# A change to a kernel

A Trainium2 kernel in raw Bass. Each change is traced through the code before it is run; then its result is given, and at the end why.

## The inputs

From the reference program:

~~~python
kernel_name = 'mk_adaln_d1_jaxref_r4_3e44fa'
_drawn_inputs = setup_inputs
def setup_inputs(seed: int=0):
    np.random.seed(seed)
    _w = jnp.asarray
    def _L0_attn_setup():
        import jax, jax.numpy as jnp
        import numpy as np
        DIM = 256
        HEADS = 16
        HEAD_DIM = DIM // HEADS
        ROPE_BASE = 500000.0
        SCALE = HEAD_DIM ** (-0.5)
        def _rope_cos_sin(T, dtype=jnp.float32):
            inv_freq = 1.0 / ROPE_BASE ** (jnp.arange(0, HEAD_DIM, 2, dtype=jnp.float32) / HEAD_DIM)
            t = jnp.arange(T, dtype=jnp.float32)
            freqs = t[:, None] * inv_freq[None, :]
            emb = jnp.concatenate([freqs, freqs], axis=-1)
            return (jnp.cos(emb).astype(dtype), jnp.sin(emb).astype(dtype))
        def _rotate_half(x):
            x1, x2 = jnp.split(x, 2, axis=-1)
            return jnp.concatenate([-x2, x1], axis=-1)
        def _apply_rope(x, cos, sin):
            return x * cos + _rotate_half(x) * sin
        key = jax.random.key(seed)
        k1, k2, k3 = jax.random.split(key, 3)
        B, T = (4, 1024)
        x = jax.random.normal(k1, (B, T, DIM), dtype=jnp.float32)
        W_qkv = jax.random.normal(k2, (DIM, 3 * DIM), dtype=jnp.float32) * DIM ** (-0.5)
        W_out = jax.random.normal(k3, (DIM, DIM), dtype=jnp.float32) * DIM ** (-0.5)
        return {'x': x, 'W_qkv': W_qkv, 'W_out': W_out}
    _L0_attn_in = _L0_attn_setup()
    def _L0_ffn_setup():
        import jax, jax.numpy as jnp
        import numpy as np
        E = 8
        K = 2
        CF = 1.25
        key = jax.random.key(seed)
        kx, kr, kg, ku, kd = jax.random.split(key, 5)
        D, F = (256, 1024)
        x = jax.random.normal(kx, (4, 512, D), dtype=jnp.float32)
        router_w = 0.02 * jax.random.normal(kr, (E, D), dtype=jnp.float32)
        wg = jax.random.normal(kg, (E, D, F), dtype=jnp.float32) / np.sqrt(D)
        wu = jax.random.normal(ku, (E, D, F), dtype=jnp.float32) / np.sqrt(D)
        wd = jax.random.normal(kd, (E, F, D), dtype=jnp.float32) / np.sqrt(F)
        return {'x': x, 'router_w': router_w, 'wg': wg, 'wu': wu, 'wd': wd}
    _L0_ffn_in = _L0_ffn_setup()
    _L0_c = _w((lambda *s: np.random.randn(*s).astype(np.float32) * 0.05)(2, 256))
    _L0_wmod = _w((lambda *s: np.random.randn(*s).astype(np.float32) * 0.05)(256, 6 * 256) * 256 ** (-0.5))
    _d = {'L0_attn_x': _L0_attn_in['x'], 'L0_attn_W_qkv': _L0_attn_in['W_qkv'], 'L0_attn_W_out': _L0_attn_in['W_out'], 'L0_ffn_router_w': _L0_ffn_in['router_w'], 'L0_ffn_wg': _L0_ffn_in['wg'], 'L0_ffn_wu': _L0_ffn_in['wu'], 'L0_ffn_wd': _L0_ffn_in['wd'], 'L0_c': _L0_c, 'L0_wmod': _L0_wmod}
    _x0 = _d['L0_attn_x']
    _d['L0_attn_x'] = jax.random.normal(jax.random.fold_in(jax.random.key(seed), 1), (2, 2048, 256), dtype=_x0.dtype)
    del _x0
    return _d
def setup_inputs(seed=0):
    import zlib
    import numpy as np
    out = dict(_drawn_inputs(seed))
    spreads = {}
    factors = {'L0_attn_W_qkv': 7.195, 'L0_attn_W_out': 6.558}
    for name, (base, spread) in spreads.items():
        noise = np.random.default_rng([zlib.crc32(name.encode()), seed]).standard_normal(out[name].shape)
        drawn = base * np.exp(spread * noise) if base else spread * noise
        out[name] = jnp.asarray(drawn.astype(out[name].dtype))
    for name, factor in factors.items():
        out[name] = (out[name] * factor).astype(out[name].dtype)
    return out
~~~

## The kernel

This version passes the check below. Parts that the changes do not touch are left out, as marked.

~~~python
from contextlib import ExitStack
import concourse.bass as bass
from concourse import mybir
P = 128
F32, F32R = mybir.dt.float32, mybir.dt.float32r
BF16, I32, U32 = mybir.dt.bfloat16, mybir.dt.int32, mybir.dt.uint32
ALU = mybir.AluOpType
ACT = mybir.ActivationFunctionType
AX = mybir.AxisListType.X
AXY = mybir.AxisListType.XY
B, T, D = 2, 2048, 256
H, HD = 16, 16
HALF = HD // 2
N = B * T
NT = N // P
TB = NT // B
KC = D // P
HC = H // KC
E, TOPK, F = 8, 2, 1024
CAP = int(1.25 * N / E)
CT = CAP // P
ROW_GROUPS = ((0, 1), (2,), (3, 4))
XG = len(ROW_GROUPS)
FC = F // P
HCAP = CAP // 2
PARTS = ((0, 3), (3, CT))
WIDE = 3 * P
LAST = CT - 3
WEIGHT_LOADS = 2 * KC + 1
WU = 5 * P + P
LAG = TB + 2
GATE_STEP = 5
Q_SCALE = float(HD) ** -0.5
LN_EPS, DEN_EPS, TOPW_EPS, GATE_MIN = 1e-5, 1e-6, 1e-6, 0.25
TOP_BIT = 29
PLACES = ((0, 1), (1, E))
GROUPS = ((0, TB), (TB, NT - 8), (NT - 8, NT))
CHOICE = 9
DIGITS = (TOP_BIT + 1) // 2
HIGH = 8
LOW_BITS = 2 * (DIGITS - HIGH)
NV = 2
XF = 4
ROWS = 32
ROW_BITS = 5
BLOCKS = CAP // ROWS
Q = P // ROWS
BAND = NV * BLOCKS
class Step:
    def __init__(self, k, j, rep):
        self.k, self.j, self.rep = k, j, rep
    def t(self, off):
        return self.k * 2 + (self.j + off)
    def par(self, off):
        return (self.j + off) % 2
    def half(self, off):
        return self.k + (self.j + off) // 2
def wait(eng, sem, value):
    if isinstance(value, int) and value <= 0:
        return
    assert isinstance(value, int) or bass.sinput_min_value(value) > 0
    eng.wait_ge(sem, value)
def wait_apart(eng, sem, value, apart):
    wait(eng, sem, value)
    eng.sem_inc(apart, 1)
def steps(eng, emit, segments):
    for lo, hi, looped in segments:
        if looped:
            with eng.Fori(lo // 2, hi // 2) as k:
                emit(Step(k, 0, lo))
                emit(Step(k, 1, lo + 1))
        else:
            for s in range(lo, hi):
                emit(Step(s // 2, s % 2, s))
ATT = [(-3, NT + TB + 7, False)]
def spared(s):
    return 2 <= s.rep < TB
FIRST_CHOICE = NT + 4
SECOND_CHOICE = NT + LAG - 6
EX_STEPS = (FIRST_CHOICE + 1, SECOND_CHOICE + 1)
def alone(s):
    return s.rep >= NT + 2
def stages(s):
    r = s.rep
    u = r - LAG
    on = lambda t: 0 <= t < NT
    return dict(xload=on(r + 4), stats=on(r + 3), norm=on(r + 2), trh=on(r + 1), qkv=on(r), feat=on(r - 1), kv=on(r - 2), qstore=on(r - 3),
                qload=on(u + 1), xrload=on(u), att=on(u), proj=on(u - 1), scale2=on(u - 2), second=on(u - 3),
                trx2=on(u - 2), logit=on(u - 3), h2st=on(u - 4))
def build_program(nc, x, w_qkv, w_out, router, wg, wu, wd, c, wmod, rope, consts, out):
    xt = x.rearrange("b (n p) d -> (b n) p d", p=P)
    out_rows = out.rearrange("b t d -> (b t) d")
    out_t = out_rows.rearrange("(n p) d -> n p d", p=P)
    h2_rows = nc.dram_tensor("h2_rows", (N, 2 * D + E), F32, kind="Internal").ap()
    h2_t = h2_rows[:, 0:D].rearrange("(n p) d -> n p d", p=P)
    gate_t = h2_rows[:, D:2 * D].rearrange("(b n p) d -> b p n d", b=B, p=P)
    w_t = h2_rows[:, 2 * D:].rearrange("(n p) e -> p n e", p=P)
    q_store = nc.dram_tensor("q_store", (NT, P, D), F32, kind="Internal").ap()
    mod_store = nc.dram_tensor("mod_store", (B, 4, D), F32, kind="Internal").ap()
    with ExitStack() as ctx:
        def sb(name, shape, dt=F32):
            return ctx.enter_context(nc.sbuf_tensor(name, shape, dt))
        def sem(name):
            return ctx.enter_context(nc.semaphore(name))
        bank = [ctx.enter_context(nc.psum_tensor(f"bank{i}", [P, 512], F32)) for i in range(8)]
        const_sb = sb("const_sb", [P, 3 * P + HC + E])
        ident = const_sb[:, 0:P]
        blk = const_sb[:, P:2 * P + HC]
        sel_e = const_sb[:, 2 * P + HC:2 * P + HC + E]
        same_f = const_sb[:, 2 * P + HC + E:]
        same_e = sb("same_e", [P, P], BF16)
        own_q, same_r = sb("own_q", [P, Q], BF16), sb("same_r", [P, P], BF16)
# ... lines 113 to 115 left out
        before, zeros_b = sb("before", [P, P], BF16), sb("zeros_b", [P, P], BF16)
# ... lines 117 to 161 left out
        facts = sb("facts", [P, NT, NV, BLOCKS], BF16)
        g_idx = [sb(f"g_idx{i}", [P, CT], I32) for i in range(2)]
        s_idx = [sb(f"s_idx{i}", [P, CT], I32) for i in range(2)]
        w_slot = [sb(f"w_slot{i}", [P, CT]) for i in range(2)]
        w_raw = sb("w_raw", [P, FC, WU])
        w_h, w_l = sb("w_h", [P, FC, WU], F32R), sb("w_l", [P, FC, WU], F32R)
        own = ExitStack()
        def sa(name, shape, dt=F32):
            return own.enter_context(nc.sbuf_tensor(name, shape, dt))
# ... lines 171 to 208 left out
        pre = sb("pre", [P, 2, E, NT])
        xg = [sb(f"xg{i}", [P, CT, 2 * D + E]) for i in range(2)]
        xT_h = [sb(f"xT_h{i}", [P, KC, CAP], F32R) for i in range(2)]
        xT_l = [sb(f"xT_l{i}", [P, KC, CAP], F32R) for i in range(2)]
# ... lines 213 to 215 left out
        hid_l = [sb(f"hid_l{i}", [P, CAP], F32R) for i in range(2)]
        yo = sb("yo", [P, CT, D])
        qk_ps = bank[0][:, :]
        v_ps = bank[1][:, 0:D]
# ... lines 220 to 223 left out
        def lg_ps(s, t):
            return bank[t % 2][:, 0:E] if alone(s) else bank[2][:, KC * (P + HC):KC * (P + HC) + E]
# ... lines 226 to 232 left out
        def kept_at(j):
            return (j // 2) % 2 * LAST * P if j >= FC else 0
        def last_y(a):
            return (bank[4][:, 0:D], bank[4][:, D:2 * D], bank[5][:, 0:D], bank[6][:, 0:D], bank[7][:, 0:D])[a]
# ... lines 237 to 248 left out
        tr_q, qT_d, kv_d, kvb_d, kvb_link = (sem(n) for n in ("tr_q", "qT_d", "kv_d", "kvb_d", "kvb_link"))
        o_d, dmax, drec, att_d = sem("o_d"), sem("dmax"), sem("drec"), sem("att_d")
        tr_o, oT_d, y_d, x2_d = sem("tr_o"), sem("oT_d"), sem("y_d"), sem("x2_d")
        bn2, ag2, stat2, pow2, scale2 = (sem(n) for n in ("bn2", "ag2", "stat2", "pow2", "scale2"))
        norm2, pm2, h2_d = sem("norm2"), sem("pm2"), sem("h2_d")
        tr_x2, x2T_d, lg_d, lgc = sem("tr_x2"), sem("x2T_d"), sem("lg_d"), sem("lgc")
        max_d, pick_d, choice_d, ex_d = sem("max_d"), sem("pick_d"), sem("choice_d"), sem("ex_d")
        row_d, colr_d, colr_z, sumr_d, router_d = (sem(n) for n in ("row_d", "colr_d", "colr_z", "sumr_d", "router_d"))
        r_dve, r_act, r_pe = sem("r_dve"), sem("r_act"), sem("r_pe")
        cnt_d, cnta_d, tot_d, won_d, cand_d, val_d = (sem(n) for n in ("cnt_d", "cnta_d", "tot_d", "won_d", "cand_d", "val_d"))
        pre_d = sem("pre_d")
        in_d, tn_d, ri_d = sem("in_d"), sem("tn_d"), sem("ri_d")
        band_d, diag_d, place_d, spot_d = (sem(n) for n in ("band_d", "diag_d", "place_d", "spot_d"))
        facts_d, look_d, idx_d = (sem(n) for n in ("facts_d", "look_d", "idx_d"))
        raw_a, raw_b, sp_h, sp_l = (sem(n) for n in ("raw_a", "raw_b", "sp_h", "sp_l"))
        ga_d = [sem(f"ga_d{g}") for g in range(XG)]
        trx_d, xh_d, xl_d = sem("trx_d"), sem("xh_d"), sem("xl_d")
        gu_d, silu_d, hid_d, hh_d, hl_d, dn_d = (sem(n) for n in ("gu_d", "silu_d", "hid_d", "hh_d", "hl_d", "dn_d"))
        y_tile, y_last, ws_d = sem("y_tile"), sem("y_last"), sem("ws_d")
        st_gate, st_w, ym_d, sc_d = sem("st_gate"), sem("st_w"), sem("ym_d"), sem("sc_d")
        apart = sem("apart")
        wm = wmod.rearrange("(c p) n -> p c n", p=P)
        wq = w_qkv.rearrange("(c p) n -> p c n", p=P)
        block = ctx.enter_context(nc.Block())
        @block.sync
        def _(sp):
            sp.dma_start(c_sb[:, :], c).then_inc(ld_c, 16)
            sp.dma_start(x_in[0][:, :], xt[0]).then_inc(ld_x[0], 16)
            sp.dma_start(x_in[1][:, :], xt[1]).then_inc(ld_x[1], 16)
            rope_t = rope.rearrange("(n p) d -> p n d", p=P)
            sp.dma_start(rope_sb[:, 0:2, :], rope_t[:, 0:2, :]).then_inc(ld_const, 16)
            def load_weights(e, lo, done, parts=range(WEIGHT_LOADS)):
                hi = lo + FC // 2
                for part in parts:
                    if part < 2 * KC:
                        w, at, k = (wg, wu)[part // KC], (0, 2 * P)[part // KC], part % KC
                        src = w[e, k * P:(k + 1) * P, :].rearrange("p (f n) -> p f n", n=P)[:, lo:hi, :]
                        dst = w_raw[:, lo:hi, at + k * P:at + (k + 1) * P]
                    else:
                        src = wd[e].rearrange("(f p) n -> p f n", p=P)[:, lo:hi, :]
                        dst = w_raw[:, lo:hi, 4 * P:]
                    sp.dma_start(dst, src).then_inc(done, 16)
            def step(s):
# ... lines 292 to 301 left out
                if on["h2st"]:
                    o = -LAG - 4
                    wait(sp, h2_d, s.t(o + 1))
                    sp.dma_start(h2_t[s.t(o)], h2[s.par(o)][:, :]).then_inc(st_h2[s.par(o)], 16)
                if on["scale2"]:
                    o = -LAG - 2
# ... lines 308 to 341 left out
            for b in range(B):
                sp.dma_start(gate_t[b], mod_all[:, b, 3, :].unsqueeze(1).to_broadcast([P, TB, D])).then_inc(st_gate, 16)
            sp.wait_ge(r_dve, 3)
            sp.dma_start(w_t, wgt[:, :, :]).then_inc(st_w, 16)
            sp.wait_ge(sp_h, 4)
            sp.wait_ge(sp_l, 4)
            sp.wait_ge(trx_d, XG)
            load_weights(1, 0, raw_a)
            def expert(e, last):
                if last >= 1:
                    return
                wait(sp, sp_h, e * FC + FC)
                wait(sp, sp_l, e * FC + FC)
                wait(sp, trx_d, (e + 1) * XG + 1)
                load_weights(e + 1, FC // 2, raw_b)
                if last == 0:
                    wait(sp, sp_h, e * FC + FC + FC // 2)
                    wait(sp, sp_l, e * FC + FC + FC // 2)
                    load_weights(e + 2, 0, raw_a)
# ... lines 361 to 363 left out
            expert(E - 2, 0.5)
            sp.wait_ge(sc_d, E * CT * 16 + 16)
        @block.gpsimd
        def _(pool):
# ... lines 368 to 438 left out
                if on["qkv"]:
                    wait(pool, rope_m, s.t(1))
                    wait(pool, feat_d, s.t(-1))
                    nc.gpsimd.tensor_tensor(rot[s.par(0)][:, :], rot_a[:, :], rot_b[:, :], ALU.add).then_inc(rope_d, 1)
                if s.rep == 2:
                    pool.dma_start(pad[:, :], rope[0:1, 0:HALF]).then_inc(sc_d, 16)
                if s.rep == 4:
                    pool.wait_ge(pe_pre, 3)
                    nc.gpsimd.memset(reset[:, :, :], 1.0).then_inc(plink_s, 1)
                    pool.wait_ge(plink_s, 14)
                    nc.gpsimd.memset(reset[:, :, 0:1], 0.0).then_inc(plink_s, 1)
            steps(pool, step, ATT)
            def gather(e, par):
                for a in range(CT):
                    nc.gpsimd.indirect_dma_start(
                        out=xg[par][:, a, :], out_offset=None, in_=h2_rows,
                        in_offset=bass.IndirectOffsetOnAxis(ap=g_idx[par][:, a:a + 1], axis=0))\
                        .then_inc(ga_d[next(g for g, t in enumerate(ROW_GROUPS) if a in t)], 16)
            def scatter(e, par):
                wait_apart(pool, sc_d, e * CT * 16 + 16, apart)
                for a in range(CT):
                    wait_apart(pool, ym_d, e * CT + a + 1, apart)
                    nc.gpsimd.indirect_dma_start(
                        out=out_rows, out_offset=bass.IndirectOffsetOnAxis(ap=s_idx[par][:, a:a + 1], axis=0),
                        in_=yo[:, a, :], in_offset=None, compute_op=ALU.add).then_inc(sc_d, 16)
            for i in range(2):
                pool.wait_ge(st_h2[i], NT // 2 * 16)
            for i in range(3):
                pool.wait_ge(st_x2[i], len(range(i, NT, 3)) * 16)
            pool.wait_ge(st_gate, B * 16)
            pool.wait_ge(st_w, 16)
            pool.wait_ge(idx_d, 1)
            gather(0, 0)
            pool.wait_ge(idx_d, 2)
            gather(1, 1)
            def expert(e, par):
                wait_apart(pool, ym_d, e * CT, apart)
                wait_apart(pool, idx_d, e + 2, apart)
                gather(e + 1, 1 - par)
                scatter(e - 1, 1 - par)
# ... lines 479 to 484 left out
        def _(act):
# ... lines 486 to 493 left out
            def exp_logits(g):
                lo, hi = GROUPS[g]
                act.wait_ge(r_act, g + 1)
                nc.scalar.activation(ex[:, lo:hi, :], over[:, lo:hi, :], ACT.Exp).then_inc(ex_d, 1)
            def copy_v(s):
                wait(act, qkv_done, s.t(1))
                wait(act, kv_d, s.t(-1))
                if s.rep < 2:
                    act.wait_ge(plink_s, 6)
                nc.scalar.copy(vx[s.par(0)][:, :, 0:P], v_ps.rearrange("p (c n) -> p c n", c=KC)).then_inc(v_done, 1)
# ... lines 504 to 552 left out
                def copy_x2(o):
                    wait(act, tr_x2, s.t(o + 1))
                    wait(act, lg_d, s.t(o))
                    nc.scalar.copy(x2T[:, :], x2T_ps).then_inc(x2T_d, 1)
# ... lines 557 to 582 left out
            def split_high(e, f, count, implied=False):
                raw = raw_a if f < FC // 2 else raw_b
                wait(act, raw, (e + 1) * WEIGHT_LOADS * 16)
                if not implied:
                    wait(act, dn_d, count - FC + 1)
                nc.scalar.copy(w_h[:, f, :], w_raw[:, f, :]).then_inc(sp_h, 1)
            for f in range(FC - 2):
                split_high(0, f, f)
            def x_high(e, par, g, bk=7):
                at, n = ROW_GROUPS[g][0] * P, len(ROW_GROUPS[g]) * P
                wait(act, trx_d, e * XG + g + 1)
                nc.scalar.copy(xT_h[par][:, :, at:at + n],
                               bank[bk][:, 0:2 * n].rearrange("p (c n) -> p c n", c=KC)).then_inc(xh_d, 1)
            def opening_silu(j):
                act.wait_ge(gu_d, j + 1)
                if j >= 2:
                    act.wait_ge(hid_d, j - 1)
                nc.scalar.activation(act_g[j % 2][:, 0:HCAP], bank[2 * (j % 2)][:, 0:HCAP], ACT.Silu).then_inc(silu_d, 1)
            def opening_high(j):
                f, h = j % 2, j // 2
                act.wait_ge(hid_d, j + 1)
                nc.scalar.copy(hid_h[f][:, h * HCAP:(h + 1) * HCAP], hid[f][:, 0:HCAP]).then_inc(hh_d, 1)
# ... lines 605 to 617 left out
            def expert(e, par, first=False):
                xf = XF
                for f in range(2 if first else 0, FC):
                    for h in range(2):
                        i = e * 2 * FC + 2 * f + h
                        wait(act, gu_d, i + 1)
                        wait(act, hid_d, i - 1)
                        nc.scalar.activation(act_g[h][:, 0:HCAP], bank[2 * h][:, 0:HCAP], ACT.Silu).then_inc(silu_d, 1)
                        wait(act, hid_d, i + 1)
                        wait(act, dn_d, e * FC + f - 1)
                        nc.scalar.copy(hid_h[f % 2][:, h * HCAP:(h + 1) * HCAP], hid[h][:, 0:HCAP]).then_inc(hh_d, 1)
                    if xf <= f < xf + XG:
                        x_high(e + 1, 1 - par, f - xf)
                    if f < 2:
                        split_high(e, FC - 2 + f, e * FC + FC - 2 + f, implied=True)
                    else:
                        split_high(e + 1, f - 2, e * FC + FC + f - 2)
# ... lines 635 to 653 left out
        def _(dve):
            chain = [0]
            def link(ins):
                chain[0] += 1
                ins.then_inc(link_s, 1)
                dve.wait_ge(link_s, chain[0])
            V = nc.vector
            dve.wait_ge(pe_pre, 1)
            V.tensor_copy(cT[:, :, :], bank[0][:, 0:KC * B].rearrange("p (c b) -> p c b", c=KC)).then_inc(dve_pre, 1)
            def mod_cols():
                dve.wait_ge(pe_pre, 2)
                V.tensor_copy(mod_col[:, 0, :, :], bank[1][:, 0:KC * B].rearrange("p (c b) -> p c b", c=KC))\
                    .then_inc(dve_pre, 1)
                V.tensor_scalar(mod_col[:, 1, :, :], bank[1][:, KC * B:2 * KC * B].rearrange("p (c b) -> p c b", c=KC),
                                1.0, None, ALU.add).then_inc(dve_pre, 1)
            def w_low(i):
                sl = slice(i * D, (i + 1) * D)
                dve.wait_ge(act_pre, 2 + i)
                return V.tensor_tensor(wqkv_l[:, :, sl], wqkv_sb[:, :, sl], wqkv_h[:, :, sl].bitcast(F32), ALU.subtract)
            def mod_rows(part):
                g_ps = (row_ps[0][:, 0:D], row_ps[1][:, D:])
                if part == 0:
                    dve.wait_ge(pe_pre, 3)
                    V.tensor_copy(routerT[:, :, :], bank[6][:, 0:KC * E].rearrange("p (c e) -> p c e", c=KC))
                    V.tensor_copy(mod_row[:, 1, :], row_ps[0][:, D:]).then_inc(row_d, 1)
                    V.tensor_scalar(mod_row[:, 2, :], row_ps[1][:, 0:D], 1.0, None, ALU.add).then_inc(row_d, 1)
                    dve.wait_ge(ld_blk, 16)
                    V.tensor_copy(same_e[:, :], same_f)
                    V.tensor_scalar(same_n[:, :], same_f, -0.5, None, ALU.mult)
                    return
                i = (part - 1) % 2
# ... lines 685 to 695 left out
            def router_products():
                dve.wait_ge(colr_d, 1)
                V.tensor_tensor(col_r[:, :, :, :], routerT[:, :, :].unsqueeze(2).to_broadcast([P, KC, 2 * B, E]),
                                colr_ps.unsqueeze(3).to_broadcast([P, KC, 2 * B, E]), ALU.mult).then_inc(colr_z, 1)
            def router_centred():
                dve.wait_ge(sumr_d, 1)
                V.scalar_tensor_tensor(router_c[:, :, :], sumr_ps[:, 0:B * E].unsqueeze(1).to_broadcast([P, KC, B * E]), -1.0 / D,
                                       col_r[:, :, 0:B, :].rearrange("p k j e -> p k (j e)"), ALU.mult, ALU.add)\
                    .then_inc(router_d, 1)
                V.tensor_copy(router_0[:, :], sumr_ps[:, B * E:]).then_inc(router_d, 1)
            def gate_wout(b):
                dve.wait_ge(ld_ga, B * 16)
                V.tensor_tensor(wout_g[b][:, :, :], wout_sb[:, :, :],
                                mod_all[:, b, 0, :].unsqueeze(1).to_broadcast([P, KC, D]), ALU.mult).then_inc(dve_pre, 1)
            def variance(st, mv, bn, ag, count):
                wait_apart(dve, bn, count, apart)
                V.bn_aggr(mv[:, :], st[:, :]).then_inc(ag, 1)
            def finish_stats(mv, nm, ve, ag, done, count):
                dve.wait_ge(ag, count)
                V.tensor_scalar(nm[:, :], mv[:, 0:1], -1.0, None, ALU.mult)
                V.tensor_scalar(ve[:, :], mv[:, 1:2], LN_EPS, None, ALU.add).then_inc(done, 1)
            def first_stats(s):
                wait(dve, ld_x[s.par(3)], (s.half(3) + 1) * 16)
                V.bn_stats(st1[:, :], x_in[s.par(3)][:, :]).then_inc(bn1, 1)
            def variance2(s, o):
                variance(st2, mv2, bn2, ag2, s.t(o + 1))
                wait(dve, scale2, s.t(o - 1))
                finish_stats(mv2, nm2[s.par(o)], ve2[s.par(o)], ag2, stat2, s.t(o + 1))
            def between(s):
                return stages(s)["qkv"] and stages(s)["scale2"]
            TT, RED = V.tensor_tensor, V.tensor_reduce
            def state(b):
                dve.wait_ge(kv_d, (b + 1) * TB)
                V.tensor_tensor(kvb[b][:, :, 0:P], kv_ps[:, :, 0:P],
                                blk[:, 0:P].unsqueeze(1).to_broadcast([P, KC, P]), ALU.mult)
                V.tensor_tensor(kvb[b][:, :, P:], kv_ps[:, :, P:P + 1].to_broadcast([P, KC, HC]),
                                blk[:, P:].unsqueeze(1).to_broadcast([P, KC, HC]), ALU.mult).then_inc(kvb_d, 1)
            def finish_logits(s):
                t = s.t(-LAG - 3)
                b = t // TB
                dve.wait_ge(lg_d, t + 1)
                dve.wait_ge(pow2, t + 1)
                V.scalar_tensor_tensor(logits[:, t, :], lg_ps(s, t), rs2[:, t:t + 1], router_0[:, b * E:(b + 1) * E],
                                       ALU.mult, ALU.add).then_inc(lgc, 1)
            def pick_values(t):
                dve.wait_ge(lgc, t + 1)
                V.max(ranked[:, t, :], logits[:, t, :]).then_inc(max_d, 1)
            def pick_places(t):
                dve.wait_ge(max_d, t + 1)
                V.max_index(place_of[:, t, :], ranked[:, t, :], logits[:, t, :]).then_inc(pick_d, 1)
# ... lines 746 to 781 left out
            def step(s):
# ... lines 783 to 833 left out
                if on["att"]:
                    o = -LAG
                    wait(dve, o_d, s.t(o + 1))
                    V.tensor_scalar(den_m[:, :, :], o_ps[:, :, P:], DEN_EPS, None, ALU.max).then_inc(dmax, 1)
                    if on["logit"]:
                        finish_logits(s)
# ... lines 840 to 913 left out
            bits = bank[0][:, 0:2 * P].bitcast(I32)
            link(V.tensor_scalar(valI[:, :], bits, LOW_BITS, None, ALU.arith_shift_right))
            V.tensor_copy(val[:, :], valI[:, :]).then_inc(val_d, 1)
            dve.wait_ge(val_d, 1)
            def count_round(n):
                limits = first_cand[:, n // HIGH, :] if n in (0, HIGH) else cand[:, :]
                for d in range(2):
                    ins = V.tensor_scalar(hit[:, d, :], val[:, :], limits[:, d:d + 1], 0.0, ALU.is_ge,
                                          ALU.add, accum_out=cnt[:, d:d + 1])
                ins.then_inc(cnt_d, 1)
                V.tensor_tensor(below[:, :], limits, drop[:, n, :], ALU.subtract)
            def settle_round(n, out):
                dve.wait_ge(tot_d, n + 1)
                V.scalar_tensor_tensor(beats[:, :], bank[1][:, 0:3], float(CAP), unit[:, n:n + 1].to_broadcast([P, 3]),
                                       ALU.is_ge, ALU.mult, accum_out=won[:, :]).then_inc(won_d, 1)
                dve.wait_ge(won_d, n + 1)
                w = out.shape[1]
                V.tensor_scalar(out, below[:, 0:w], won[:, 0:1], None, ALU.add).then_inc(cand_d, 1)
                dve.wait_ge(cand_d, n + 1)
            for n in range(HIGH):
                count_round(n)
                if n == 0:
                    link(V.tensor_scalar(restI[:, :], bits, (1 << LOW_BITS) - 1, None, ALU.bitwise_and))
                if n == 1:
                    V.tensor_copy(rest_v[:, :], restI[:, :])
# ... lines 939 to 942 left out
            for n in range(HIGH, DIGITS):
                count_round(n)
                if n == HIGH:
                    link(V.tensor_copy(thr_h[:, :], cand[:, 0:1]))
                    link(V.tensor_scalar(thr_h[:, :], thr_h[:, :], LOW_BITS, None, ALU.logical_shift_left))
                settle_round(n, cand[:, :] if n < DIGITS - 1 else thr_l[:, :])
            link(TT(thr_l[:, :], thr_l[:, :], thr_h[:, :], ALU.bitwise_or))
            V.tensor_scalar(thr_sel[:, :], sel_e[:, :], thr_l[:, 0:1].bitcast(F32), None, ALU.mult).then_inc(r_dve, 1)
            dve.wait_ge(r_pe, 2)
            link(V.tensor_copy(thr_b[:, :], bank[2][:, 0:E]))
            dve.wait_ge(plink_s, 15)
            def place_masks(part):
                lo, hi = PLACES[part]
                tb = thr_b[:, lo:hi].unsqueeze(1).to_broadcast([P, NT, hi - lo])
                for k, op in enumerate((ALU.is_gt, ALU.is_equal)):
                    ins = TT(mask2[:, k, lo:hi, :].rearrange("p e n -> p n e"), wgt[:, :, lo:hi], tb, op)
                ins.then_inc(r_dve, 1)
            def place_counts(part):
# ... lines 961 to 968 left out
                link(ins)
                V.tensor_scalar(above[:, lo:hi], run[:, 0, lo:hi, NT - 1], 1.0, None, ALU.add)
                V.scalar_tensor_tensor(flat(pre[:, 0, lo:hi, :]), flat(run[:, 0, lo:hi, :]), 1.0, rel[0], ALU.add, ALU.add)
                TT(flat(pre[:, 1, lo:hi, :]), flat(run[:, 1, lo:hi, :]), rel[1], ALU.add).then_inc(pre_d, 1)
            def place_slots(part):
                lo, hi = PLACES[part]
                dve.wait_ge(pre_d, part + 1)
                above_b = above[:, lo:hi].unsqueeze(2).to_broadcast([P, hi - lo, NT])
                p0, p1 = pre[:, 0, lo:hi, :], pre[:, 1, lo:hi, :]
                link(TT(p1, p1, above_b, ALU.add))
                TT(p0, p0, mask2[:, 0, lo:hi, :], ALU.mult)
                link(TT(p1, p1, mask2[:, 1, lo:hi, :], ALU.mult))
                link(V.scalar_tensor_tensor(slot[:, lo:hi, :], p0, -1.0, p1, ALU.add, ALU.add))
            place_masks(0)
            place_counts(0)
            place_slots(0)
            def describe_blocks(e):
                sl = slot[:, e, :]
                V.tensor_scalar(block_no[:, :], sl, ROW_BITS, None, ALU.arith_shift_right).then_inc(tn_d, 1)
                dve.wait_ge(tn_d, e + 1)
                TT(in_block[:, :, :], block_no[:, :].unsqueeze(2).to_broadcast([P, NT, BLOCKS]),
                   block_id[:, :].unsqueeze(1).to_broadcast([P, NT, BLOCKS]), ALU.is_equal).then_inc(in_d, 1)
                V.scalar_tensor_tensor(row_in[:, :], block_no[:, :], -float(ROWS), sl, ALU.mult, ALU.add).then_inc(ri_d, 1)
            def describe_facts(e, part):
                sl = slice(part * NT // 2, (part + 1) * NT // 2)
                if part == 0:
                    wait(dve, look_d, e)
                    dve.wait_ge(in_d, e + 1)
                TT(facts[:, sl, :, :], vals[:, sl, :].unsqueeze(3).to_broadcast([P, NT // 2, NV, BLOCKS]),
                   in_block[:, sl, :].unsqueeze(2).to_broadcast([P, NT // 2, NV, BLOCKS]), ALU.mult)
            def describe_rows(e, part):
                if part == 0:
                    dve.wait_ge(ri_d, e + 1)
                sl = slice(part * NT // 2, (part + 1) * NT // 2)
                TT(onehot[:, sl, :], iota_s[:, 0:ROWS].unsqueeze(1).to_broadcast([P, NT // 2, ROWS]),
                   row_in[:, sl].unsqueeze(2).to_broadcast([P, NT // 2, ROWS]), ALU.is_equal).then_inc(facts_d, 1)
            def describe(e):
                describe_blocks(e)
                for part in range(2):
                    describe_facts(e, part)
                    describe_rows(e, part)
            def find_diagonal(e):
                dve.wait_ge(look_d, e + 1)
                TT(band[:, :, :], bank[7][:, 0:Q * BAND].rearrange("p (q n) -> p q n", q=Q),
                   own_q[:, :].unsqueeze(2).to_broadcast([P, Q, BAND]), ALU.mult).then_inc(band_d, 1)
                dve.wait_ge(band_d, e + 1)
                with nc.allow_low_precision(reason="seven bits of each row number are whole and exact"):
                    RED(diag[:, :], band[:, :, :].rearrange("p q n -> p n q"), AX, ALU.add).then_inc(diag_d, 1)
            def find_tokens(e, par):
                dve.wait_ge(place_d, e + 1)
                TT(spot[:, :].rearrange("p (m q) -> p m q", q=Q),
                   bank[7][:, Q * BAND:(Q + 1) * BAND].rearrange("p (m q) -> p m q", q=Q),
                   own_q[:, :].unsqueeze(1).to_broadcast([P, BAND // Q, Q]), ALU.mult).then_inc(spot_d, 1)
                dve.wait_ge(spot_d, e + 1)
                with nc.allow_low_precision(reason="row numbers under 4096 are whole and exact"):
                    RED(g_idx[par][:, :], spot[:, :].rearrange("p (v a q) -> p a v q", v=NV, q=Q), AXY, ALU.add)\
                        .then_inc(idx_d, 1)
            def find_targets(e, par):
                V.tensor_copy(s_idx[par][:, :], g_idx[par][:, :])
            def find_weights(e, par):
                dve.wait_ge(trx_d, e * XG + XG)
                V.tensor_copy(w_slot[par][:, :], xg[par][:, :, 2 * D + e]).then_inc(ws_d, 1)
            def split_low(e, f, count):
                wait(dve, sp_h, count + 1)
                V.tensor_tensor(w_l[:, f, :], w_raw[:, f, :], w_h[:, f, :].bitcast(F32), ALU.subtract).then_inc(sp_l, 1)
            describe(0)
            find_diagonal(0)
            find_tokens(0, 0)
            place_masks(1)
            for f in range(4):
                split_low(0, f, f)
            place_counts(1)
            def x_low(e, par, g, bk=7):
                at, n = ROW_GROUPS[g][0] * P, len(ROW_GROUPS[g]) * P
                wait(dve, xh_d, e * XG + g + 1)
                sl = slice(at, at + n)
                V.tensor_tensor(xT_l[par][:, :, sl], bank[bk][:, 0:2 * n].rearrange("p (c n) -> p c n", c=KC),
                                xT_h[par][:, :, sl].bitcast(F32), ALU.subtract).then_inc(xl_d, 1)
            place_slots(1)
            x_low(0, 0, 0, bk=0)
            x_low(0, 0, 1, bk=1)
            split_low(0, 4, 4)
            def weigh(e, par, lo=0, hi=CT):
                wait(dve, sc_d, e * CT * 16 + 16)
                wait(dve, ws_d, e + 1)
                for a in range(lo, hi):
                    if a == CT - 1:
                        wait(dve, dn_d, (e + 1) * FC)
                    elif a % 2 == 0:
                        wait(dve, y_tile, e * (CT // 2) + a // 2 + 1)
                    V.scalar_tensor_tensor(yo[:, a, :], bank[4 + a // 2][:, a % 2 * D:(a % 2 + 1) * D],
                                           w_slot[par][:, a:a + 1], xg[par][:, a, D:2 * D], ALU.mult, ALU.mult).then_inc(ym_d, 1)
            def opening(j):
                dve.wait_ge(silu_d, j + 1)
                if j >= 2:
                    dve.wait_ge(hh_d, j - 1)
                V.tensor_tensor(hid[j % 2][:, 0:HCAP], act_g[j % 2][:, 0:HCAP], bank[2 * (j % 2) + 1][:, 0:HCAP], ALU.mult)\
                    .then_inc(hid_d, 1)
            def opening_low(j):
                f, cols = j % 2, slice(j // 2 * HCAP, (j // 2 + 1) * HCAP)
                dve.wait_ge(hh_d, j + 1)
                V.tensor_tensor(hid_l[f][:, cols], hid[f][:, 0:HCAP], hid_h[f][:, cols].bitcast(F32), ALU.subtract)\
                    .then_inc(hl_d, 1)
            opening(0)
            describe_blocks(1)
            x_low(0, 0, 2, bk=7)
            opening_low(0)
            opening(1)
            describe_facts(1, 0)
            opening_low(1)
            opening(2)
            opening_low(2)
            opening(3)
            opening_low(3)
            describe_facts(1, 1)
            describe_rows(1, 0)
            describe_rows(1, 1)
            split_low(0, 5, 5)
            def expert(e, par, first=False, ahead=True):
                def hidden(f, h):
                    i = e * 2 * FC + 2 * f + h
                    wait(dve, silu_d, i + 1)
                    wait(dve, hh_d, i - 1)
                    V.tensor_tensor(hid[h][:, 0:HCAP], act_g[h][:, 0:HCAP], bank[2 * h + 1][:, 0:HCAP], ALU.mult)\
                        .then_inc(hid_d, 1)
                def hidden_low(f, h):
                    wait(dve, hh_d, e * 2 * FC + 2 * f + h + 1)
                    V.tensor_tensor(hid_l[f % 2][:, h * HCAP:(h + 1) * HCAP], hid[h][:, 0:HCAP],
                                    hid_h[f % 2][:, h * HCAP:(h + 1) * HCAP].bitcast(F32), ALU.subtract)\
                        .then_inc(hl_d, 1)
                def describe_ahead(f):
                    if f == 2:
                        describe_blocks(e + 2)
                    if f in (3, 4):
                        describe_facts(e + 2, f - 3)
                    if f == 5:
                        describe_rows(e + 2, 0)
                        describe_rows(e + 2, 1)
                xf = XF
                for f in range(2 if first else 0, FC):
                    hidden(f, 0)
                    if f == 2 and first:
                        split_low(0, FC - 2, FC - 2)
                    if f == 0:
                        weigh(e - 1, 1 - par, 0, 2)
                    if f == 1:
                        find_tokens(e + 1, 1 - par)
                    if ahead:
                        describe_ahead(f)
                    if f == 3:
                        find_targets(e, par)
                    hidden_low(f, 0)
                    hidden(f, 1)
                    if f == 0:
                        weigh(e - 1, 1 - par, 2)
                    if f == 3 and first:
                        find_tokens(1, 1)
                    if f == 4:
                        find_weights(e, par)
                    hidden_low(f, 1)
                    if f == 2 and first:
                        split_low(0, FC - 1, FC - 1)
                    if xf <= f < xf + XG:
                        x_low(e + 1, 1 - par, f - xf)
                    if f < 2:
                        split_low(e, FC - 2 + f, e * FC + FC - 2 + f)
                    else:
                        split_low(e + 1, f - 2, e * FC + FC + f - 2)
                    if f == 2 and first:
                        find_diagonal(1)
                    if f == FC - 1 and ahead:
                        find_diagonal(e + 2)
# ... lines 1141 to 1146 left out
            def weigh_last(e, par, a):
                V.scalar_tensor_tensor(yo[:, a, :], last_y(a), w_slot[par][:, a:a + 1], xg[par][:, a, D:2 * D],
                                       ALU.mult, ALU.mult).then_inc(ym_d, 1)
            def last_expert(e, par):
                for j in range(2 * FC):
                    lo, hi = PARTS[j // FC]
                    n, i, h = (hi - lo) * P, e * 2 * FC + j, j % 2
                    dve.wait_ge(silu_d, i + 1)
                    dve.wait_ge(hh_d, i - 1)
                    V.tensor_tensor(hid[h][:, 0:n], act_g[h][:, 0:n], bank[2 * h + 1][:, 0:n], ALU.mult).then_inc(hid_d, 1)
                    if j == 0:
                        weigh(e - 1, 1 - par)
                    if j == 3:
                        find_targets(e, par)
                    if j == 4:
                        find_weights(e, par)
                        dve.wait_ge(ws_d, e + 1)
                    dve.wait_ge(hh_d, i + 1)
                    at = kept_at(j)
                    V.tensor_tensor(hid_l[h][:, at:at + n], hid[h][:, 0:n], hid_h[h][:, at:at + n].bitcast(F32),
                                    ALU.subtract).then_inc(hl_d, 1)
                    if j < 2:
                        split_low(e, FC - 2 + j, e * FC + FC - 2 + j)
                    if j == FC + 1:
                        dve.wait_ge(sc_d, e * CT * 16 + 16)
                        dve.wait_ge(dn_d, e * FC + FC)
                        for a in range(*PARTS[0]):
                            weigh_last(e, par, a)
                for a in range(*PARTS[1]):
                    dve.wait_ge(y_last, a - PARTS[1][0] + 1)
                    weigh_last(e, par, a)
            last_expert(E - 1, (E - 1) % 2)
        @block.tensor
        def _(pe):
            MM = nc.tensor.matmul
            TR = nc.tensor.transpose
            PASSES = ((0, 0), (0, 1), (1, 0))
# ... lines 1184 to 1197 left out
            def product(out, x, w, cols):
                n = 0
                for k in range(KC):
                    for j, i in ((0, 0), (0, 1), (1, 0)):
                        ins = MM(out, x[j][:, k, :], w[i][:, k, cols], start=n == 0, stop=n == 3 * KC - 1)
                        n += 1
                return ins
            def mod_rows(i):
                pe.wait_ge(ld_rest, 64)
                for k in range(KC):
                    at = 2 * D + i * 2 * D
                    last = MM(row_ps[i], cT[:, k, :], wmod_sb[:, k, at:at + 2 * D], start=k == 0, stop=k == KC - 1)
                if i == 1:
                    for k in range(KC):
                        last = TR(bank[6][:, k * E:(k + 1) * E], router_sb[:, k * P:(k + 1) * P], ident[0:E, 0:E])
                    last.then_inc(pe_pre, 1)
            def router_columns():
                pe.wait_ge(row_d, 2)
                for k in range(KC):
                    for i in range(2):
                        last = TR(colr_ps[:, k, i * B:(i + 1) * B], mod_row[0:B, 2 - i, k * P:(k + 1) * P], ident[0:B, 0:B])
                last.then_inc(colr_d, 1)
            def router_sums():
                pe.wait_ge(colr_z, 1)
                for k in range(KC):
                    last = MM(sumr_ps, ones_f[:, :], col_r[:, k, :, :].rearrange("p j e -> p (j e)"), start=k == 0, stop=k == KC - 1)
                last.then_inc(sumr_d, 1)
            def logit_product(s):
                t = s.t(-LAG - 3)
                b = t // TB
                wait(pe, x2T_d, t + 1)
                wait(pe, lgc, t - 1 if alone(s) else t)
                for k in range(KC):
                    last = MM(lg_ps(s, t), x2T[:, k * P:(k + 1) * P], router_c[:, k, b * E:(b + 1) * E],
                              start=k == 0, stop=k == KC - 1)
                last.then_inc(lg_d, 1)
# ... lines 1234 to 1330 left out
            def keep_on(b, count):
                for _ in range(count):
                    MM(bank[b][:, :].rearrange("p (a n) -> p a n", n=P), ones_b[:, :],
                       ones_b[:, :].unsqueeze(1).to_broadcast([P, 4, P]), start=True, stop=True)
# ... lines 1335 to 1355 left out
            def count_masks(part):
                lo, hi = PLACES[part]
                for k in range(2):
                    cols = slice(k * (hi - lo) * NT, (k + 1) * (hi - lo) * NT)
                    masks = mask2[:, k, lo:hi, :].rearrange("p e n -> p (e n)")
                    MM(bank[3 + 2 * part][:, cols], before[:, :], masks, start=True, stop=True)
                    last = MM(bank[4 + 2 * part][:, cols], ones_b[:, :], masks, start=True, stop=True)
                last.then_inc(r_pe, 1)
            count_masks(0)
            def look(e):
                for n in range(0, NT, Q):
                    if n % (NT // 2) == 0:
                        wait(pe, facts_d, e * 2 + n // (NT // 2) + 1)
                    last = MM(bank[7][:, 0:Q * BAND], onehot[:, n:n + Q, :].rearrange("p n r -> p (n r)"),
                              facts[:, n:n + Q, :, :].rearrange("p n v a -> p (n v a)"), start=n == 0, stop=n == NT - Q)
                last.then_inc(look_d, 1)
            def place(e):
                wait(pe, diag_d, e + 1)
                MM(bank[7][:, Q * BAND:(Q + 1) * BAND], same_r[:, :], diag[:, :], start=True, stop=True).then_inc(place_d, 1)
            def transpose_x(e, par, g, first=False):
                tiles = ROW_GROUPS[g]
                wait(pe, ga_d[g], (e + 1) * len(tiles) * 16)
                if not first:
                    wait(pe, xl_d, e * XG + g)
                    wait(pe, idx_d, e + 1)
                for k in range(KC):
                    for j, a in enumerate(tiles):
                        at = (k * len(tiles) + j) * P
                        last = TR(bank[(0, 1, 7)[g] if first else 7][:, at:at + P], xg[par][:, a, k * P:(k + 1) * P], ident[:, :])
                last.then_inc(trx_d, 1)
            keep_on(6, 17)
            look(0)
# ... lines 1388 to 1397 left out
            def opening(j):
                f, h = j % 2, j // 2
                W, XT = (w_h, w_l), (xT_h[0], xT_l[0])
                pe.wait_ge(sp_l, f + 1)
                pe.wait_ge(xl_d, XG - 1 + h)
                if j >= 2:
                    pe.wait_ge(hid_d, j - 1)
# ... lines 1405 to 1415 left out
            def gate_up(e, par, f):
                W, XT = (w_h, w_l), (xT_h[par], xT_l[par])
                wait(pe, sp_l, e * FC + f + 1)
                for h in range(2):
                    if f == 0:
                        wait(pe, xl_d, e * XG + XG - 1 + h)
                    wait(pe, hid_d, e * 2 * FC + 2 * f + h - 1)
                    cols = slice(h * HCAP, (h + 1) * HCAP)
# ... lines 1424 to 1432 left out
            def down(e, f, pieces=2):
                wait(pe, hh_d, e * 2 * FC + 2 * f + pieces)
                wait(pe, hl_d, e * 2 * FC + 2 * f + pieces)
                if f == 0:
                    wait(pe, ym_d, e * CT)
                for a in range(CT):
                    for n, (i, j) in enumerate(PASSES):
# ... lines 1440 to 1446 left out
            def last_gate_up(e, par, j):
                W, XT = (w_h, w_l), (xT_h[par], xT_l[par])
                (lo, hi), f, h = PARTS[j // FC], j % FC, j % 2
                pe.wait_ge(sp_l, e * FC + f + 1)
                if j == 0:
                    pe.wait_ge(xl_d, e * XG + XG)
                pe.wait_ge(hid_d, e * 2 * FC + j - 1)
                for m in range(2):
# ... lines 1455 to 1461 left out
                last.then_inc(gu_d, 1)
            def last_down(e, j, tiles=None):
                (lo, hi), f, h = PARTS[j // FC], j % FC, j % 2
                pe.wait_ge(hh_d, e * 2 * FC + j + 1)
                pe.wait_ge(hl_d, e * 2 * FC + j + 1)
                if j == 0:
                    pe.wait_ge(ym_d, e * CT)
                for a in tiles or range(lo, hi):
                    for n, (i, x) in enumerate(PASSES):
# ... lines 1471 to 1478 left out
            def expert(e, par, first=False, ahead=True, then_last=False):
                xf = XF
                for f in range(2, FC):
                    gate_up(e, par, f)
                    if f == 2 and first:
                        pe.wait_ge(idx_d, 1)
                        look(1)
                    if f == 3 and first:
                        place(1)
                    if xf <= f < xf + XG and not first:
                        transpose_x(e + 1, 1 - par, f - xf)
                    down(e, f - 1)
                    if xf <= f < xf + XG and first:
                        transpose_x(e + 1, 1 - par, f - xf)
                    if f == FC - 1 and ahead:
                        wait(pe, xl_d, e * XG + 2 * XG)
                        look(e + 2)
                if then_last:
                    last_gate_up(e + 1, 1 - par, 0)
                    down(e, FC - 1)
                    return
                gate_up(e + 1, 1 - par, 0)
                down(e, FC - 1)
                if ahead:
                    place(e + 2)
                gate_up(e + 1, 1 - par, 1)
                down(e + 1, 0)
# ... lines 1506 to 1537 left out
def kernel(L0_attn_x, L0_attn_W_qkv, L0_attn_W_out, L0_ffn_router_w, L0_ffn_wg, L0_ffn_wu, L0_ffn_wd, L0_c, L0_wmod):
# ... lines 1539 to 1552 left out
    ], axis=1).astype(np.float32)
# ... lines 1554 to 1558 left out
    aps = {n: nc.dram_tensor(n, a.shape, mybir.dt.from_np(a.dtype), kind="ExternalInput").ap()
           for n, a in arrays.items()}
    out = nc.dram_tensor("out", (B, T, D), F32, kind="ExternalOutput").ap()
# ... lines 1562 to 1565 left out
~~~

## The check

Each version is built for the chip and then run in the instruction-level simulator with its race detector on. The run must end, and the outputs must be finite and agree with the reference within bounds. A version can fail by a data race, a semaphore race, a deadlock, NaN or inf, wrong values, a read of memory that it has not written, or a refusal by the build. The simulator fills memory that was never written with NaN and refuses most reads of bytes that still belong to an earlier tile.

## Change 1, to the kernel above

~~~diff
--- before.py
+++ after.py
@@ -91,10 +91,11 @@
     xt = x.rearrange("b (n p) d -> (b n) p d", p=P)
     out_rows = out.rearrange("b t d -> (b t) d")
     out_t = out_rows.rearrange("(n p) d -> n p d", p=P)
-    h2_rows = nc.dram_tensor("h2_rows", (N, 2 * D + E), F32, kind="Internal").ap()
-    h2_t = h2_rows[:, 0:D].rearrange("(n p) d -> n p d", p=P)
-    gate_t = h2_rows[:, D:2 * D].rearrange("(b n p) d -> b p n d", b=B, p=P)
-    w_t = h2_rows[:, 2 * D:].rearrange("(n p) e -> p n e", p=P)
+    h2_rows = nc.dram_tensor("h2_rows", (N, D), F32, kind="Internal").ap()
+    g_rows = nc.dram_tensor("g_rows", (N, D + E), F32, kind="Internal").ap()
+    h2_t = h2_rows.rearrange("(n p) d -> n p d", p=P)
+    gate_t = g_rows[:, 0:D].rearrange("(b n p) d -> b p n d", b=B, p=P)
+    w_t = g_rows[:, D:].rearrange("(n p) e -> p n e", p=P)
     q_store = nc.dram_tensor("q_store", (NT, P, D), F32, kind="Internal").ap()
     mod_store = nc.dram_tensor("mod_store", (B, 4, D), F32, kind="Internal").ap()
     with ExitStack() as ctx:
@@ -261,7 +262,7 @@
         band_d, diag_d, place_d, spot_d = (sem(n) for n in ("band_d", "diag_d", "place_d", "spot_d"))
         facts_d, look_d, idx_d = (sem(n) for n in ("facts_d", "look_d", "idx_d"))
         raw_a, raw_b, sp_h, sp_l = (sem(n) for n in ("raw_a", "raw_b", "sp_h", "sp_l"))
-        ga_d = [sem(f"ga_d{g}") for g in range(XG)]
+        ga_d, ga_rest = [sem(f"ga_d{g}") for g in range(XG)], sem("ga_rest")
         trx_d, xh_d, xl_d = sem("trx_d"), sem("xh_d"), sem("xl_d")
         gu_d, silu_d, hid_d, hh_d, hl_d, dn_d = (sem(n) for n in ("gu_d", "silu_d", "hid_d", "hh_d", "hl_d", "dn_d"))
         y_tile, y_last, ws_d = sem("y_tile"), sem("y_last"), sem("ws_d")
@@ -451,9 +452,13 @@
             def gather(e, par):
                 for a in range(CT):
                     nc.gpsimd.indirect_dma_start(
-                        out=xg[par][:, a, :], out_offset=None, in_=h2_rows,
+                        out=xg[par][:, a, 0:D], out_offset=None, in_=h2_rows,
                         in_offset=bass.IndirectOffsetOnAxis(ap=g_idx[par][:, a:a + 1], axis=0))\
                         .then_inc(ga_d[next(g for g, t in enumerate(ROW_GROUPS) if a in t)], 16)
+                for a in range(CT):
+                    nc.gpsimd.indirect_dma_start(
+                        out=xg[par][:, a, D:], out_offset=None, in_=g_rows,
+                        in_offset=bass.IndirectOffsetOnAxis(ap=g_idx[par][:, a:a + 1], axis=0)).then_inc(ga_rest, 16)
             def scatter(e, par):
                 wait_apart(pool, sc_d, e * CT * 16 + 16, apart)
                 for a in range(CT):
@@ -1026,7 +1031,7 @@
             def find_targets(e, par):
                 V.tensor_copy(s_idx[par][:, :], g_idx[par][:, :])
             def find_weights(e, par):
-                dve.wait_ge(trx_d, e * XG + XG)
+                wait(dve, ga_rest, (e + 1) * CT * 16)
                 V.tensor_copy(w_slot[par][:, :], xg[par][:, :, 2 * D + e]).then_inc(ws_d, 1)
             def split_low(e, f, count):
                 wait(dve, sp_h, count + 1)
@@ -1044,10 +1049,9 @@
                 sl = slice(at, at + n)
                 V.tensor_tensor(xT_l[par][:, :, sl], bank[bk][:, 0:2 * n].rearrange("p (c n) -> p c n", c=KC),
                                 xT_h[par][:, :, sl].bitcast(F32), ALU.subtract).then_inc(xl_d, 1)
-            place_slots(1)
             x_low(0, 0, 0, bk=0)
             x_low(0, 0, 1, bk=1)
-            split_low(0, 4, 4)
+            place_slots(1)
             def weigh(e, par, lo=0, hi=CT):
                 wait(dve, sc_d, e * CT * 16 + 16)
                 wait(dve, ws_d, e + 1)
@@ -1083,6 +1087,7 @@
             describe_facts(1, 1)
             describe_rows(1, 0)
             describe_rows(1, 1)
+            split_low(0, 4, 4)
             split_low(0, 5, 5)
             def expert(e, par, first=False, ahead=True):
                 def hidden(f, h):
~~~

### Trace

1. The hunks in order.
   - Hunk 1 splits DRAM `h2_rows` (N, 520) into `h2_rows` (N, 256) and `g_rows` (N, 264), and redefines `h2_t`, `gate_t` and `w_t`.
   - Hunk 2 adds one semaphore, `ga_rest`.
   - Hunk 3 makes `gather` issue five DMAs into `xg[par][:, a, 0:D]` on `ga_d[g]`, then five into `xg[par][:, a, D:]` on `ga_rest`.
   - Hunk 4 makes `find_weights` wait on `ga_rest` instead of `trx_d`.
   - Hunk 5 moves `place_slots(1)` after `x_low(0, 0, 0)` and `x_low(0, 0, 1)`, and removes `split_low(0, 4, 4)` there.
   - Hunk 6 puts `split_low(0, 4, 4)` just before `split_low(0, 5, 5)`.

2. Hunk 1: are the bytes of both tables written before the gathers?
   - `h2_t[s.t(o)]` fills whole 256-wide rows. Pool waits `st_h2[i]` at `NT // 2 * 16` for both parities.
   - `gate_t[b]` fills columns 0..255 of `g_rows` for both b, and `pool.wait_ge(st_gate, B * 16)` covers it.
   - `w_t` fills columns 256..263, and `pool.wait_ge(st_w, 16)` covers it.
   - The widths agree: `xg` rows have 520 floats, `0:D` takes 256 and `D:` takes 264. Column `2 * D + e` of `xg` is column `D + e` of `g_rows`, which is expert e's weight.
   - Those Pool waits close this hunk.

3. Hunk 3, legality. Both new gathers are issued from GpSimd, move F32 to F32, and have a contiguous last dim on the SBUF side. The table is a whole DRAM tensor, and the index column `g_idx[par][:, a:a + 1]` is unchanged. Increments are 16. Nothing illegal shows.

4. Hunk 3, reuse of `xg` and `g_idx`.
   - Could `gather(e + 1, 1 - par)` overwrite gates still being read? Pool first waits `ym_d` at e * CT, so every `weigh(e - 1)` product is complete. `weigh` itself waits `ws_d`, so the weight copy of that expert is complete too. The readers of the old contents are done.
   - `find_tokens(e + 1, 1 - par)` rewrites the `g_idx` that `gather(e - 1)` used as addresses. The main half is done through `ga_d`, `trx_d`, `xh_d` and `x_low`. The other half is what `find_weights(e - 1)` waits for, through `ga_rest` at e * 80. Whether this wait really means that the five DMAs of expert e - 1 landed, step 5 must decide.

5. Hunk 4: which increments can meet `wait(dve, ga_rest, (e + 1) * CT * 16)`?
   - For e = 0 the threshold is 80. `gather(0, 0)` contributes five times 16 = 80.
   - `gather(1, 1)` contributes another 80 and is issued after `pool.wait_ge(idx_d, 2)`. The second `idx_d` increment comes from `find_tokens(1, 1)`, called on DVE at `if f == 3 and first:`. `find_weights(0, 0)` comes at `if f == 4:`, later on that queue. So Pool may issue gather 1 before DVE reaches the wait for 80.
   - Is something forcing gather 0's second half to be complete before gather 1 is issued? Pool's waits between them are only `idx_d` at 2. DVE's path to `find_tokens(1, 1)` passes `x_low(0, ...)`, which follows the transposes. Those wait `ga_d[g]`, which counts the first half alone. No instruction waits on `ga_rest` before `find_weights(0)`.
   - The ten `ga_rest` DMAs of gathers 0 and 1 can therefore be in flight together, and the value 80 can be made up of part of gather 0 plus part of gather 1.

6. Does queue order save it? All ten come from Pool.
   - The Trainium skill's DMA page says two DMAs through the same engine are not ordered and nothing orders DMAs across the 16 engines. It warns that two in-flight DMAs sharing one semaphore let the later one's early completions fill the count, and asks for one semaphore per in-flight slot.
   - Issue order is thus no closing argument. The wait of 80 can be met by different increments.

7. Middle trip, e = 3.
   - The threshold is 320. In `expert(3)` Pool waits `ym_d` at 15 (finished in `weigh(2)` at f = 0) and `idx_d` at 5 (from `find_tokens(4)` at f = 1), then issues `gather(4)`.
   - `find_weights(3)` is at f = 4, so gather 4 can add to `ga_rest` before DVE reaches this wait.
   - Does `ym_d` at 15 imply gather 3's second half? It implies `ws_d` at 3, hence `ga_rest` at 240, and also the wait in `weigh(2)` for `sc_d` at 176, so `scatter(1)`, which Pool issued behind `gather(3)`, is complete. So it does: a GpSimd DMA's increment comes from all 16 engines, and each engine's part lands after that engine's earlier writes.

8. Last trip, e = 7. The threshold is 640 = 8 * 80, the total if every expert is gathered once, so no later increments exist and this wait is exact. It is also reachable, so the wait does not hang. The fault is in the earlier experts.

9. Comparison with the older wait. `trx_d` at e * XG + XG rested on `ga_d[g]` waits placed in the preceding expert. Gather e + 1 is issued only after `ym_d` at e * CT, by which time those transposes are done: for expert e they run at f = 4..6 of expert e - 1, before that expert's down products end. Each `ga_d[g]` therefore never held two experts in flight. The new wait sits one expert later, behind the issue of the next gather, and loses that property.

10. Consequence for memory. When the count is met by mixed increments, `V.tensor_copy(w_slot[par]..., xg[par][:, :, 2 * D + e])` is not ordered after gather e's writes. That is an unordered DMA write against a read, behind the ambiguous semaphore.

11. Hunk 5: does the move break `place_slots(1)`? It waits `pre_d` at 2, set by `place_counts(1)` earlier on DVE (partly left out). It writes `slot[:, 1:, :]`, whose next shown reader is `describe_blocks(1)`, still later, and its last write is linked. `x_low` on banks 0 and 1 waits `xh_d` at 1 and 2, produced by PE and ACT from gather 0. The printed lines of that path need nothing from `place_slots(1)`.

12. Hunk 6: could `split_low(0, 4, 4)` starve anyone? SP's early wait is `sp_l` at 4, met by the four calls for f = 0..3. `opening` on PE needs f + 1, at most 2. `gate_up` for f = 4 needs 5, and the moved call precedes DVE's `expert` loop. Counting order 4 then 5 is kept, and its `sp_h` at 5 comes from ACT's early loop over six slices. No cycle shows.

13. Weighing. Layout, table writes and the moved calls close. The one fault is `ga_rest`, a single semaphore for two experts' gathers: Pool may issue expert 1's increments before DVE's wait for expert 0, with no wait separating the two batches. It exists at e = 0 and needs no wrong value to be visible to a race detector. The related data hazard on `xg` ranks second, since it follows from the ambiguous count. The forecast is a semaphore race at the `ga_rest` wait in `find_weights`.

Verdict before the run: it fails with a semaphore race (chance of passing: 9 in 100).

### Result

The version failed with a semaphore race.

~~~text
SemaphoreRace: DVE (I-5216) waits for semaphore $211 ga_rest >= 80, which can be met by Pool (I-1422) (incremented it to 16), Pool (I-1425) (incremented it to 32), Pool (I-1428) (incremented it to 48), Pool (I-1431) (incremented it to 64), Pool (I-1434) (incremented it to 80) and also by Pool (I-1453) (incremented it to 96), Pool (I-1456) (incremented it to 112), Pool (I-1459) (incremented it to 128), Pool (I-1462) (incremented it to 144), Pool (I-1465) (incremented it to 160): on hardware the wait may pass after either.
~~~

## Trying a fix

Step 5 found it: DVE's `ga_rest >= 80` is `find_weights(0, 0)`; the Pool increments to 16..80 are `gather(0, 0)`, those to 96..160 are `gather(1, 1)`. Each `par` needs its own semaphore and count, keeping two experts' gathers apart.

~~~diff
--- before.py
+++ after.py
@@ -263,5 +263,5 @@
         facts_d, look_d, idx_d = (sem(n) for n in ("facts_d", "look_d", "idx_d"))
         raw_a, raw_b, sp_h, sp_l = (sem(n) for n in ("raw_a", "raw_b", "sp_h", "sp_l"))
-        ga_d, ga_rest = [sem(f"ga_d{g}") for g in range(XG)], sem("ga_rest")
+        ga_d, ga_rest = [sem(f"ga_d{g}") for g in range(XG)], [sem(f"ga_rest{i}") for i in range(2)]
         trx_d, xh_d, xl_d = sem("trx_d"), sem("xh_d"), sem("xl_d")
         gu_d, silu_d, hid_d, hh_d, hl_d, dn_d = (sem(n) for n in ("gu_d", "silu_d", "hid_d", "hh_d", "hl_d", "dn_d"))
@@ -459,5 +459,5 @@
                     nc.gpsimd.indirect_dma_start(
                         out=xg[par][:, a, D:], out_offset=None, in_=g_rows,
-                        in_offset=bass.IndirectOffsetOnAxis(ap=g_idx[par][:, a:a + 1], axis=0)).then_inc(ga_rest, 16)
+                        in_offset=bass.IndirectOffsetOnAxis(ap=g_idx[par][:, a:a + 1], axis=0)).then_inc(ga_rest[par], 16)
             def scatter(e, par):
                 wait_apart(pool, sc_d, e * CT * 16 + 16, apart)
@@ -1032,5 +1032,5 @@
                 V.tensor_copy(s_idx[par][:, :], g_idx[par][:, :])
             def find_weights(e, par):
-                wait(dve, ga_rest, (e + 1) * CT * 16)
+                wait(dve, ga_rest[par], e * CT * 8 + (2 - par) * CT * 8)
                 V.tensor_copy(w_slot[par][:, :], xg[par][:, :, 2 * D + e]).then_inc(ws_d, 1)
             def split_low(e, f, count):
~~~

Counts are 80, 80, 160, 160, up to 320 for e = 6 and 7. `gather(e + 2)` reuses a semaphore only after `ym_d` at (e + 1) * CT, hence after `ws_d` at e + 1 and the wait in `find_weights(e)`. The formula needs `par` to be e's parity and avoids dividing a possible loop value. One more semaphore is small; a fault hidden behind the first remains the main risk. Chance of passing: 88 in 100.

The patched version passed the check.

The run confirms that two semaphores, one per `par`, pass the check; the patched version was not run on a chip. It cures the fault: a batch's semaphore is reused only after its wait. "Each `par` needs its own semaphore" is too strong, since waiting for the full count before releasing the next gather would also do. The patch costs one semaphore and keeps the overlap of successive gathers. The moved calls were not tested alone. That `par` is the parity of e in every call rests partly on left-out lines, since the calls of `expert` on Pool and on DVE are not all printed.

## Why change 1 failed

The message reports the ambiguous wait, and the Trainium skill's DMA page gives the rule: DMAs in flight on one semaphore may fill each other's count, and a shared queue does not make one complete before the next. So a chip could copy stale weights into `w_slot` (not run).

In the earlier kernel, one gather brought the whole row, counted on `ga_d`; `find_weights` followed through `trx_d`, and the transposes had consumed that count before the next gather could start.

The trace in hindsight. Step 5 decided it, with step 6 giving the chip's rule. Step 9 is false for the first expert: "Gather e + 1 is issued only after `ym_d` at e * CT". `gather(1, 1)` is gated by `idx_d` at 2, and `ym_d` at 0 would prove nothing. There DVE's three `x_low(0, ...)` calls before `find_tokens(1, 1)` show that expert 0's transposes are done. The hazard on `xg` in step 10 follows from the ambiguous count, and the `g_idx` doubt in step 4 rests on the same wait; neither was run separately. The patched version closes both: the wait in `find_weights(e)` now counts only gathers of one parity, and it precedes on DVE both the gate reads in `weigh(e)` and the rewrite of that `g_idx` in `find_tokens(e + 2)`. Steps 11 and 12 touch partly left-out code, but their printed counts hold.

To carry over. When successive batches of DMAs share one semaphore and a wait counts only some of them, check that every increment it does not count is ordered after that wait or after the increments it does count, even if its threshold is arithmetically right.
